# A change to a kernel

A Trainium2 kernel in Tile for eight cores. Each change is traced through the code before it is run; then its result is given, and at the end why.

## The reference

~~~python
import numpy as np
import jax
import jax.numpy as jnp
def _softmax(x, axis=-1):
    return jax.nn.softmax(x, axis=axis)
def _gelu(x):
    return jax.nn.gelu(x, approximate=True)
def _silu(x):
    return jax.nn.silu(x)
def _sigmoid(x):
    return jax.nn.sigmoid(x)
def _layernorm(x, axis=-1, eps=1e-05):
    m = jnp.mean(x, axis=axis, keepdims=True)
    v = jnp.var(x, axis=axis, keepdims=True)
    return (x - m) / jnp.sqrt(v + eps)
def _scatter_add(tgt, idx, src, axis=0):
    return tgt.at[idx].add(src)
def _segment_sum(src, seg, n):
    return jax.ops.segment_sum(src, seg, n)
kernel_name = 'mk_recurrent_d1_jaxref_r8_bebc3c'
def setup_float32(seed: int=0):
    np.random.seed(seed)
    _w = jnp.asarray
    def _L0_attn_setup():
        import jax, jax.numpy as jnp
        import numpy as np
        B, T, D, DF, K = (4, 256, 128, 2, 7)
        H = D * DF
        def _causal_dwconv(v, w, b):
            lhs = v.transpose(0, 2, 1)
            rhs = w[:, None, :]
            y = jax.lax.conv_general_dilated(lhs, rhs, window_strides=(1,), padding=[(w.shape[-1] - 1, 0)], dimension_numbers=('NCH', 'OIH', 'NCH'), feature_group_count=w.shape[0])
            return y.transpose(0, 2, 1) + b
        def _ssm(v, log_decay, mix_w, mix_b):
            decay = jax.nn.sigmoid(log_decay)
            a = jnp.broadcast_to(decay, v.shape)
            def comb(c1, c2):
                a1, b1 = c1
                a2, b2 = c2
                return (a1 * a2, b1 * a2 + b2)
            _, y = jax.lax.associative_scan(comb, (a, v), axis=1)
            return y @ mix_w + mix_b
        key = jax.random.key(0)
        ks = jax.random.split(key, 8)
        sc = 0.02
        return {'x': jax.random.normal(ks[0], (B, T, D), jnp.float32), 'norm_gamma': jnp.ones((D,), jnp.float32), 'norm_beta': jnp.zeros((D,), jnp.float32), 'in_w': jax.random.normal(ks[1], (D, 2 * H), jnp.float32) * sc, 'in_b': jnp.zeros((2 * H,), jnp.float32), 'dw_w': jax.random.normal(ks[2], (H, K), jnp.float32) * sc, 'dw_b': jnp.zeros((H,), jnp.float32), 'log_decay': jax.random.normal(ks[3], (H,), jnp.float32), 'mix_w': jax.random.normal(ks[4], (H, H), jnp.float32) * sc, 'mix_b': jnp.zeros((H,), jnp.float32), 'out_w': jax.random.normal(ks[5], (H, D), jnp.float32) * sc, 'out_b': jnp.zeros((D,), jnp.float32)}
    _L0_attn_in = _L0_attn_setup()
    def _L0_ffn_setup():
        import jax, jax.numpy as jnp
        import numpy as np
        D_MODEL = 128
        HIDDEN = 512
        NUM_EXPERTS = 8
        TOP_K = 2
        DEPTH = 12
        DEPTH_SCALE = 1.0 / np.sqrt(DEPTH)
        key = jax.random.key(0)
        k_x, k_r, k_g, k_u, k_d = jax.random.split(key, 5)
        s_in = 1.0 / np.sqrt(D_MODEL)
        s_hid = 1.0 / np.sqrt(HIDDEN)
        return {'x': jax.random.normal(k_x, (2, 256, D_MODEL), dtype=jnp.float32), 'Wr': jax.random.normal(k_r, (D_MODEL, NUM_EXPERTS), dtype=jnp.float32) * s_in, 'Wg': jax.random.normal(k_g, (NUM_EXPERTS, D_MODEL, HIDDEN), dtype=jnp.float32) * s_in, 'Wu': jax.random.normal(k_u, (NUM_EXPERTS, D_MODEL, HIDDEN), dtype=jnp.float32) * s_in, 'Wd': jax.random.normal(k_d, (NUM_EXPERTS, HIDDEN, D_MODEL), dtype=jnp.float32) * s_hid}
    _L0_ffn_in = _L0_ffn_setup()
    _d = {'L0_attn_x': _L0_attn_in['x'], 'L0_attn_norm_gamma': _L0_attn_in['norm_gamma'], 'L0_attn_norm_beta': _L0_attn_in['norm_beta'], 'L0_attn_in_w': _L0_attn_in['in_w'], 'L0_attn_in_b': _L0_attn_in['in_b'], 'L0_attn_dw_w': _L0_attn_in['dw_w'], 'L0_attn_dw_b': _L0_attn_in['dw_b'], 'L0_attn_log_decay': _L0_attn_in['log_decay'], 'L0_attn_mix_w': _L0_attn_in['mix_w'], 'L0_attn_mix_b': _L0_attn_in['mix_b'], 'L0_attn_out_w': _L0_attn_in['out_w'], 'L0_attn_out_b': _L0_attn_in['out_b'], 'L0_ffn_Wr': _L0_ffn_in['Wr'], 'L0_ffn_Wg': _L0_ffn_in['Wg'], 'L0_ffn_Wu': _L0_ffn_in['Wu'], 'L0_ffn_Wd': _L0_ffn_in['Wd']}
    _x0 = _d['L0_attn_x']
    _d['L0_attn_x'] = jax.random.normal(jax.random.fold_in(jax.random.key(0), 1), (16, 512, 128), dtype=_x0.dtype)
    del _x0
    return _d
def reference_float32(L0_attn_x, L0_attn_norm_gamma, L0_attn_norm_beta, L0_attn_in_w, L0_attn_in_b, L0_attn_dw_w, L0_attn_dw_b, L0_attn_log_decay, L0_attn_mix_w, L0_attn_mix_b, L0_attn_out_w, L0_attn_out_b, L0_ffn_Wr, L0_ffn_Wg, L0_ffn_Wu, L0_ffn_Wd):
    def _L0_attn_ref(x, norm_gamma, norm_beta, in_w, in_b, dw_w, dw_b, log_decay, mix_w, mix_b, out_w, out_b):
        import jax, jax.numpy as jnp
        import numpy as np
        B, T, D, DF, K = (4, 256, 128, 2, 7)
        H = D * DF
        def _causal_dwconv(v, w, b):
            lhs = v.transpose(0, 2, 1)
            rhs = w[:, None, :]
            y = jax.lax.conv_general_dilated(lhs, rhs, window_strides=(1,), padding=[(w.shape[-1] - 1, 0)], dimension_numbers=('NCH', 'OIH', 'NCH'), feature_group_count=w.shape[0])
            return y.transpose(0, 2, 1) + b
        def _ssm(v, log_decay, mix_w, mix_b):
            decay = jax.nn.sigmoid(log_decay)
            a = jnp.broadcast_to(decay, v.shape)
            def comb(c1, c2):
                a1, b1 = c1
                a2, b2 = c2
                return (a1 * a2, b1 * a2 + b2)
            _, y = jax.lax.associative_scan(comb, (a, v), axis=1)
            return y @ mix_w + mix_b
        res = x
        mu = x.mean(-1, keepdims=True)
        var = x.var(-1, keepdims=True)
        xn = (x - mu) * jax.lax.rsqrt(var + 1e-05) * norm_gamma + norm_beta
        u = xn @ in_w + in_b
        g, v = jnp.split(u, 2, axis=-1)
        g = jax.nn.sigmoid(g)
        v = _causal_dwconv(v, dw_w, dw_b) + _ssm(v, log_decay, mix_w, mix_b)
        y = g * v @ out_w + out_b
        return res + y
    def _L0_ffn_ref(x, Wr, Wg, Wu, Wd):
        import jax, jax.numpy as jnp
        import numpy as np
        D_MODEL = 128
        HIDDEN = 512
        NUM_EXPERTS = 8
        TOP_K = 2
        DEPTH = 12
        DEPTH_SCALE = 1.0 / np.sqrt(DEPTH)
        B, T, C = x.shape
        flat_x = x.reshape(-1, C)
        logits = flat_x @ Wr
        top_vals, top_idx = jax.lax.top_k(logits, TOP_K)
        rw = jax.nn.softmax(top_vals.astype(jnp.float32), axis=-1).astype(x.dtype)
        combine = jnp.sum(rw[..., None] * jax.nn.one_hot(top_idx, NUM_EXPERTS, dtype=x.dtype), axis=1)
        g = jnp.einsum('nc,ech->neh', flat_x, Wg)
        u = jnp.einsum('nc,ech->neh', flat_x, Wu)
        h = jax.nn.silu(g) * u
        eo = jnp.einsum('neh,ehc->nec', h, Wd) * DEPTH_SCALE
        out = jnp.einsum('ne,nec->nc', combine, eo)
        return out.reshape(B, T, C)
    x = L0_attn_x
    xn = _layernorm(x, axis=-1)
    s = _L0_attn_ref(xn, L0_attn_norm_gamma, L0_attn_norm_beta, L0_attn_in_w, L0_attn_in_b, L0_attn_dw_w, L0_attn_dw_b, L0_attn_log_decay, L0_attn_mix_w, L0_attn_mix_b, L0_attn_out_w, L0_attn_out_b)
    g = _silu(_L0_ffn_ref(xn, L0_ffn_Wr, L0_ffn_Wg, L0_ffn_Wu, L0_ffn_Wd))
    x = x + s * g
    return x
_drawn_inputs = setup_float32
def setup_float32(seed=0):
    import zlib
    import numpy as np
    out = dict(_drawn_inputs(seed))
    spreads = {'L0_attn_norm_gamma': (1.0, 0.6),
     'L0_attn_norm_beta': (0.0, 0.8),
     'L0_attn_in_b': (0.0, 0.8),
     'L0_attn_dw_b': (0.0, 2.0),
     'L0_attn_mix_b': (0.0, 2.0),
     'L0_attn_out_b': (0.0, 2.0)}
    factors = {'L0_attn_in_w': 8.0,
     'L0_attn_dw_w': 171.409,
     'L0_attn_log_decay': 8.0,
     'L0_attn_mix_w': 8.0,
     'L0_attn_out_w': 8.0}
    for name, (base, spread) in spreads.items():
        noise = np.random.default_rng([zlib.crc32(name.encode()), seed]).standard_normal(out[name].shape)
        drawn = base * np.exp(spread * noise) if base else spread * noise
        out[name] = jnp.asarray(drawn.astype(out[name].dtype))
    for name, factor in factors.items():
        out[name] = (out[name] * factor).astype(out[name].dtype)
    return out
def setup_inputs():
    return {k: jnp.asarray(v).astype(jnp.bfloat16) for k, v in setup_float32(0).items()}
def reference(**inputs):
    out = reference_float32(**{k: v.astype(jnp.float32) for k, v in inputs.items()})
    return jax.tree.map(lambda v: v.astype(jnp.bfloat16), out)
~~~

## The kernel

This version passes the check below.

~~~python
import concourse.bass as bass
import concourse.tile as tile
from concourse import mybir
from concourse.libnrt import get_dma_mask_from_physical, logical_to_physical_core_id, PhysicalAddress
from concourse.masks import make_identity, make_upper_triangular
F32 = mybir.dt.float32
BF = mybir.dt.bfloat16
I32 = mybir.dt.int32
ACT = mybir.ActivationFunctionType
OP = mybir.AluOpType
AX = mybir.AxisListType
ET = mybir.EngineType
NE, HID, T, KC = 8, 512, 512, 7
CAP = 104
EPS = 1e-5
DSCALE = float(1.0 / (12.0 ** 0.5))
def input_shard_spec():
    return {"L0_attn_x": (("core_a", "core_b", "hbm"), None, None)}
def kernel(tc, ins, outs):
    groups = [list(range(8))]
    with (
        tc.sbuf_pool(name="const", bufs=1) as cp,
        tc.sbuf_pool(name="work", bufs=3) as kp,
        tc.psum_pool(name="ps", bufs=1) as pp,
    ):
        recv = cp.tile([128, 16, 512], BF, name="recv")
        with tc.collective(replica_groups=groups, sems=4, shared_outs=[recv[:]]) as cc:
            Kern(tc, ins, outs[0], cc, recv, cp, kp, pp).run()
class Kern:
    def __init__(self, tc, ins, out, cc, recv, cp, kp, pp):
        self.tc, self.nc, self.ins, self.out = tc, tc.nc, ins, out
        self.cc, self.recv, self.cp, self.kp, self.pp = cc, recv, cp, kp, pp
    def t(self, shape, dt, name):
        return self.cp.tile(shape, dt, name=name)
    def bank(self, i):
        return self.PS[:, i, :]
    def bankb(self, i):
        return self.PS[:, i, :].bitcast(BF)[:, 0:512].rearrange("p (n c) -> p n c", n=4)
    def load(self):
        nc, ins, t = self.nc, self.ins, self.t
        S, D = nc.scalar, nc.sync
        self.X = t([128, 8, 128], BF, "X")
        for s in range(2):
            (D if s == 0 else S).dma_start(out=self.X[:, 4 * s : 4 * s + 4, :], in_=ins["L0_attn_x"][s].rearrange("(p n) c -> p n c", n=4))
        def vec(nm, k, eng):
            v = t([128, k], BF, "v_" + nm)
            eng.dma_start(out=v[:], in_=ins["L0_attn_" + nm][:].rearrange("(k p) -> p k", p=128))
            return v
        self.inw = t([128, 512], BF, "inw")
        D.dma_start(out=self.inw[:], in_=ins["L0_attn_in_w"][:, :])
        self.dww = t([128, 2, KC], BF, "dww")
        S.dma_start(out=self.dww[:], in_=ins["L0_attn_dw_w"][:, :].rearrange("(m p) k -> p m k", p=128))
        self.wr = t([128, NE], BF, "wr")
        S.dma_start(out=self.wr[:], in_=ins["L0_ffn_Wr"][:, :])
        self.gam = vec("norm_gamma", 1, D)
        self.bet = vec("norm_beta", 1, D)
        self.inb = vec("in_b", 4, D)
        self.ldc = vec("log_decay", 2, D)
        self.mxw = t([128, 2, 256], BF, "mxw")
        D.dma_start(out=self.mxw[:], in_=ins["L0_attn_mix_w"][:, :].rearrange("(m p) k -> p m k", p=128))
        self.dwb = vec("dw_b", 2, D)
        self.mxb = vec("mix_b", 2, D)
        self.ouw = t([128, 2, 128], BF, "ouw")
        D.dma_start(out=self.ouw[:], in_=ins["L0_attn_out_w"][:, :].rearrange("(m p) k -> p m k", p=128))
        self.oub = t([128, 128], BF, "oub")
        D.dma_start(out=self.oub[:], in_=ins["L0_attn_out_b"][:].partition_broadcast(128))
        self.wg, self.wu, self.wd = [], [], []
        for e in range(NE):
            a, b, d = t([128, HID], BF, f"wg{e}"), t([128, HID], BF, f"wu{e}"), t([128, 4, 128], BF, f"wd{e}")
            D.dma_start(out=a[:], in_=ins["L0_ffn_Wg"][e])
            D.dma_start(out=b[:], in_=ins["L0_ffn_Wu"][e])
            D.dma_start(out=d[:], in_=ins["L0_ffn_Wd"][e].rearrange("(p k) c -> p k c", k=4))
            self.wg.append(a)
            self.wu.append(b)
            self.wd.append(d)
    def consts(self):
        nc, t = self.nc, self.t
        G, V, S = nc.gpsimd, nc.vector, nc.scalar
        self.PS = self.pp.tile([128, 8, 512], F32, name="PS")
        self.zer = t([128, 512], BF, "zer")
        V.memset(self.zer[:], 0.0)
        wm = t([128, 1], F32, "wm")
        V.memset(wm[:], 0.0)
        S.activation(wm[:], wm[:], ACT.Silu)
        self.ones = t([128, 128], BF, "ones")
        V.memset(self.ones[:], 1.0)
        self.ident = t([128, 128], BF, "ident")
        make_identity(nc, self.ident[:])
        self.tie = t([128, NE], F32, "tie")
        G.iota(self.tie[:], [[-1, NE]], base=NE, channel_multiplier=0, allow_small_or_imprecise_dtypes=True)
        self.ltri = t([128, 128], BF, "ltri")
        make_upper_triangular(nc, self.ltri[:], 1.0, diag=False)
        self.iota = t([128, CAP, NE], BF, "iota")
        G.iota(self.iota[:], [[1, CAP], [0, NE]], base=1, channel_multiplier=0, allow_small_or_imprecise_dtypes=True)
        self.accD = t([128, 8, 128], BF, "accD")
        self.st = t([128, 8, 6], F32, "st")
        self.mv = t([128, 8, 2], F32, "mv")
        self.rr = t([128, 2, 8], F32, "rr")
        self.nmr = t([128, 8], F32, "nmr")
        self.xn1 = t([128, 8, 128], BF, "xn1")
        self.xn2 = t([128, 8, 128], BF, "xn2")
        self.xT = t([128, 8, 128], BF, "xT")
        self.sr = t([128, 8, 128], BF, "sr")
        self.xo = t([128, 8, 128], BF, "xo")
        self.G = t([128, 8, CAP, NE], BF, "G")
        self.Gw = t([128, 8, NE, CAP], BF, "Gw")
        self.GT = t([CAP, NE, 8, 128], BF, "GT")
        self.vb = [t([128, 2, T + 8], BF, f"vb{s}") for s in range(2)]
        for s in range(2):
            V.memset(self.vb[s][:, :, 0:8], 0.0)
        self.diag = t([128, 2, KC, 128], BF, "diag")
        self.dwf = t([128, 2, KC], F32, "dwf")
        self.dec = t([128, 2], F32, "dec")
        self.thd = t([128, 2], F32, "thd")
        self.cbias = t([128, 2], F32, "cbias")
        self.inws = t([128, 512], BF, "inws")
        self.ub = t([128, 4], F32, "ub")
        self.ubh = t([128, 2], F32, "ubh")
        self.cs = t([128, NE], F32, "cs")
        self.ouwh = t([128, 2, 128], BF, "ouwh")
    def mix(self, a, b):
        for i in range(max(len(a), len(b))):
            if i < len(a):
                a[i]()
            if i < len(b):
                b[i]()
    def stats(self, s):
        V = self.nc.vector
        r = range(4 * s, 4 * s + 4)
        return [lambda n=n: V.bn_stats(self.st[:, n, :], self.X[:, n, :]) for n in r] + [
            lambda n=n: V.bn_aggr(self.mv[:, n, :], self.st[:, n, :]) for n in r]
    def rstd(self, s):
        V, t = self.nc.vector, self.t
        a = slice(4 * s, 4 * s + 4)
        var = self.mv[:, a, 1]
        ve, y, w = (t([128, 2, 4], F32, f"{k}{s}") for k in ("ve", "ynr", "wnr"))
        L = [
            lambda: V.tensor_scalar(ve[:, 0, :], var, EPS, None, OP.add),
            lambda: V.tensor_scalar(ve[:, 1, :], var, 1.0 + EPS, EPS * EPS, OP.mult, OP.add),
            lambda: V.tensor_scalar(y[:].bitcast(I32), ve[:].bitcast(I32), -0.5, 1596981241.0, OP.mult, OP.add),
        ]
        for it, (ca, cb) in enumerate(((-0.703952253, 1.681914091), (-0.5, 1.5))):
            o = self.rr[:, :, a] if it == 1 else y[:]
            L += [
                lambda ca=ca: V.scalar_tensor_tensor(w[:], y[:], ca, y[:], OP.mult, OP.mult),
                lambda: V.tensor_tensor(w[:], w[:], ve[:], OP.mult),
                lambda cb=cb, o=o: V.scalar_tensor_tensor(o, w[:], cb, y[:], OP.add, OP.mult),
            ]
        return L
    def norm2(self, s):
        V = self.nc.vector
        return [lambda n=n: V.tensor_scalar(self.xn2[:, n, :], self.X[:, n, :], self.mv[:, n, 0:1], self.rr[:, 1, n : n + 1], OP.subtract, OP.mult)
                for n in range(4 * s, 4 * s + 4)]
    def nmr_(self, s):
        a = slice(4 * s, 4 * s + 4)
        self.nc.vector.scalar_tensor_tensor(self.nmr[:, a], self.mv[:, a, 0], -1.0, self.rr[:, 0, a], OP.mult, OP.mult)
    def norm1(self, n):
        self.nc.scalar.activation(self.xn1[:, n, :], self.X[:, n, :], ACT.Identity, bias=self.nmr[:, n : n + 1], scale=self.rr[:, 0, n : n + 1])
    def resid(self, s):
        a = slice(4 * s, 4 * s + 4)
        self.nc.gpsimd.tensor_tensor(self.xo[:, a, :], self.xn1[:, a, :], self.oub[:].unsqueeze(1).to_broadcast([128, 4, 128]), OP.add)
    def raw_t(self, s):
        S, P = self.nc.scalar, self.nc.tensor
        px = self.bankb(s)
        for n in range(4):
            P.transpose(px[:, n, :], self.X[:, 4 * s + n, :], self.ident[:])
        S.copy(self.xT[:, 4 * s : 4 * s + 4, :], px)
    def prep(self):
        V, S, P = self.nc.vector, self.nc.scalar, self.nc.tensor
        ps = self.bank(7)
        for j in range(4):
            P.matmul(ps[:, j : j + 1], self.inw[:, j * 128 : (j + 1) * 128], self.bet[:, 0:1], start=True, stop=True)
        P.matmul(ps[:, 8 : 8 + NE], self.ones[:], self.wr[:], start=True, stop=True)
        S.activation(self.thd[:], self.ldc[:], ACT.Tanh, scale=0.5)
        L = [
            lambda: V.tensor_tensor(self.ub[:], ps[:, 0:4], self.inb[:], OP.add),
            lambda: V.tensor_copy(self.cs[:], ps[:, 8 : 8 + NE]),
            lambda: V.tensor_scalar(self.ubh[:], self.ub[:, 0:2], 0.5, None, OP.mult),
            lambda: V.tensor_scalar(self.dec[:], self.thd[:], 0.5, 0.5, OP.mult, OP.add),
        ]
        return L
    def diags(self, m, eng):
        if eng is self.nc.scalar:
            return [lambda k=k: eng.activation(self.diag[:, m, k, :], self.ident[:], ACT.Identity, scale=self.dwf[:, m, k : k + 1]) for k in range(KC)]
        return [lambda k=k: eng.tensor_scalar(self.diag[:, m, k, :], self.ident[:], self.dwf[:, m, k : k + 1], None, OP.mult) for k in range(KC)]
    def logits(self, s):
        P = self.nc.tensor
        self.plg = self.bank(7)[:, 64:128]
        for n in range(4 * s, 4 * s + 4):
            P.matmul(self.plg[:, n * NE : n * NE + NE], self.xT[:, n, :], self.wr[:], start=True, stop=True)
    def route_tiles(self):
        t = self.t
        sh = self.sh = [128, 8, NE]
        for k in ("lg", "lg2", "eq", "o1", "o2"):
            setattr(self, k, t(sh, F32, k))
        self.A = t(sh, BF, "A")
        self.m1, self.m2, self.q = t([128, 8], F32, "m1"), t([128, 8], F32, "m2"), t([128, 8], F32, "q")
    def route(self, s):
        V = self.nc.vector
        a = slice(4 * s, 4 * s + 4)
        sh = [128, 4, NE]
        tb = self.tie[:].unsqueeze(1).to_broadcast(sh)
        lg, lg2, eq, q = self.lg[:, a, :], self.lg2[:, a, :], self.eq[:, a, :], self.q[:, a]
        plg = self.plg[:, 32 * s : 32 * s + 32].rearrange("p (n e) -> p n e", e=NE)
        def first_max(src, m, oh):
            return [
                lambda: V.tensor_reduce(m, src, AX.X, OP.max),
                lambda: V.tensor_tensor(eq, src, m.unsqueeze(2).to_broadcast(sh), OP.is_equal),
                lambda: V.tensor_tensor(eq, eq, tb, OP.mult),
                lambda: V.tensor_reduce(q, eq, AX.X, OP.max),
                lambda: V.tensor_tensor(oh, tb, q.unsqueeze(2).to_broadcast(sh), OP.is_equal),
            ]
        o1, o2 = self.o1[:, a, :], self.o2[:, a, :]
        return ([
            lambda: V.tensor_tensor(lg, self.mv[:, a, 0].unsqueeze(2).to_broadcast(sh), self.cs[:].unsqueeze(1).to_broadcast(sh), OP.mult),
            lambda: V.tensor_tensor(lg, plg, lg, OP.subtract),
        ] + first_max(lg, self.m1[:, a], o1)
            + [lambda: V.scalar_tensor_tensor(lg2, o1, -3.0e38, lg, OP.mult, OP.add)]
            + first_max(lg2, self.m2[:, a], o2)
            + [lambda: V.tensor_tensor(self.A[:, a, :], o1, o2, OP.add)])
    def place_tiles(self):
        self.pm = self.t(self.sh, BF, "pm")
        self.cw = self.t(self.sh, BF, "cw")
        self.cmx = self.t([128, 2], F32, "cmx")
        self.flag = self.t([1, 1], I32, "flag")
    def place(self, s):
        V, P = self.nc.vector, self.nc.tensor
        a = slice(4 * s, 4 * s + 4)
        A = self.A[:, a, :]
        b = self.bank(5 if s else 7)
        pos, cnt = b[:, 128:160], b[:, 160:176]
        posv = pos.rearrange("p (n e) -> p n e", e=NE)
        P.matmul(pos, self.ltri[:], A.rearrange("p n e -> p (n e)"), start=True, stop=False)
        P.matmul(posv[:, 1::2, :], self.ones[:], A[:, 0::2, :], start=False, stop=True)
        cntv = cnt.rearrange("p (n e) -> p n e", e=NE)
        P.matmul(cntv, self.ones[:], A[:, 0::2, :], start=True, stop=False)
        P.matmul(cntv, self.ones[:], A[:, 1::2, :], start=False, stop=True)
        V.scalar_tensor_tensor(self.pm[:, a, :], posv, 1.0, A, OP.add, OP.mult)
        V.tensor_reduce(self.cmx[:, s : s + 1], cnt, AX.X, OP.max)
        if s:
            V.tensor_scalar(self.flag[:], self.cmx[0:1, 0:1], self.cmx[0:1, 1:2], float(CAP), OP.max, OP.is_gt)
    def weights(self, s):
        S, G, t = self.nc.scalar, self.nc.gpsimd, self.t
        a = slice(4 * s, 4 * s + 4)
        sh = [128, 4, NE]
        df, th, w1, w2 = (t([128, 4], F32, f"{k}{s}") for k in ("df", "thw", "w1_", "w2_"))
        o1, o2 = self.o1[:, a, :], self.o2[:, a, :]
        G.tensor_tensor(df[:], self.m1[:, a], self.m2[:, a], OP.subtract)
        G.tensor_tensor(df[:], df[:], self.rr[:, 0, a], OP.mult)
        S.activation(th[:], df[:], ACT.Tanh, scale=0.5)
        G.tensor_scalar(w1[:], th[:], 0.5, 0.5, OP.mult, OP.add)
        G.tensor_scalar(w2[:], th[:], -0.5, 0.5, OP.mult, OP.add)
        G.tensor_tensor(o1, o1, w1[:].unsqueeze(2).to_broadcast(sh), OP.mult)
        G.tensor_tensor(o2, o2, w2[:].unsqueeze(2).to_broadcast(sh), OP.mult)
        G.tensor_tensor(self.cw[:, a, :], o1, o2, OP.add)
    def trn(self, s):
        S, P, t = self.nc.scalar, self.nc.tensor, self.t
        pt = self.bankb(4)
        for n in range(4):
            P.transpose(pt[:, n, :], self.xn2[:, 4 * s + n, :], self.ident[:])
        xnT = t([128, T], BF, f"xnT{s}")
        S.copy(xnT[:].rearrange("c (p n) -> c p n", n=4), pt.rearrange("c n p -> c p n"))
        return xnT
    def vproj(self, s, xnT):
        S, P = self.nc.scalar, self.nc.tensor
        for m in range(2):
            P.matmul(self.bank(2 + m), self.inws[:, 256 + m * 128 : 384 + m * 128], xnT[:], start=True, stop=True)
        return [lambda m=m: S.activation(self.vb[s][:, m, 8:], self.bank(2 + m), ACT.Identity, bias=self.ub[:, 2 + m : 3 + m]) for m in range(2)]
    def gproj(self, m, xnT, tg, i):
        S, P = self.nc.scalar, self.nc.tensor
        P.matmul(self.bank(i), self.inws[:, m * 128 : 128 + m * 128], xnT[:], start=True, stop=True)
        return lambda: S.activation(tg[:, m, :], self.bank(i), ACT.Tanh, bias=self.ubh[:, m : m + 1], scale=0.5)
    def scan(self, s):
        V, t = self.nc.vector, self.t
        sc = t([128, 2, T], BF, f"sc{s}")
        return sc, [lambda m=m: V.tensor_tensor_scan(sc[:, m, :], self.dec[:, m : m + 1].to_broadcast([128, T]), self.vb[s][:, m, 8:], 0.0, OP.mult, OP.add)
                    for m in range(2)]
    def conv(self, s, m, i):
        P = self.nc.tensor
        for k in range(KC):
            P.matmul(self.bank(i), self.diag[:, m, k, :], self.vb[s][:, m, 2 + k : 2 + k + T], start=(k == 0), stop=False)
    def mixin(self, m, i, sc):
        P = self.nc.tensor
        for q in range(2):
            P.matmul(self.bank(i), self.mxw[:, q, m * 128 : m * 128 + 128], sc[:, q, :], start=False, stop=(q == 1))
    def gate(self, m, i, tg, gv):
        self.nc.vector.scalar_tensor_tensor(gv[:, m, :], self.bank(i), self.cbias[:, m : m + 1], tg[:, m, :], OP.add, OP.mult)
    def yproj(self, s, gv, i):
        S, P = self.nc.scalar, self.nc.tensor
        py = self.bank(i)
        a = slice(4 * s, 4 * s + 4)
        P.matmul(py, self.ident[:], self.xo[:, a, :].rearrange("p n c -> p (n c)"), start=True, stop=False)
        for n in range(4):
            for m in range(2):
                P.matmul(py[:, n * 128 : n * 128 + 128], gv[:, m, n:T:4], self.ouwh[:, m, :], start=False, stop=(n == 3 and m == 1))
        return lambda: S.copy(self.sr[:, a, :], py.rearrange("p (n c) -> p n c", n=4))
    def onehot(self, n):
        V = self.nc.vector
        V.tensor_tensor(self.G[:, n], self.iota[:], self.pm[:, n, :].unsqueeze(1).to_broadcast([128, CAP, NE]), OP.is_equal)
    def wonehot(self, n):
        self.nc.gpsimd.tensor_tensor(self.Gw[:, n], self.G[:, n].rearrange("p j e -> p e j"), self.cw[:, n, :].unsqueeze(2).to_broadcast([128, NE, CAP]), OP.mult)
    def overflow(self):
        tc, nc, t, ins = self.tc, self.nc, self.t, self.ins
        V, S, P, D, G = nc.vector, nc.scalar, nc.tensor, nc.sync, nc.gpsimd
        fv = nc.values_load(self.flag[0:1, 0:1], min_val=0, max_val=1,
                            skip_runtime_bounds_check_because="a comparison writes 0 or 1")
        cwo = t([128, 8, NE], F32, "cwo")
        cwe = t([128, 8], F32, "cwe")
        x1T = t([128, 2, 4, 128], BF, "x1T")
        acc = t([128, 8, 128], F32, "accf")
        hh = t([128, 4, T], BF, "hh")
        sl = t([128, T], BF, "slo")
        a, b, d = t([128, HID], BF, "wgo"), t([128, HID], BF, "wuo"), t([128, 4, 128], BF, "wdo")
        with tc.If(fv > 0, preferred_fallthrough_block=False):
            V.scalar_tensor_tensor(cwo[:], self.pm[:], float(CAP), self.cw[:], OP.is_gt, OP.mult)
            V.memset(acc[:], 0.0)
            for s in range(2):
                p1 = self.bankb(5)
                for n in range(4):
                    P.transpose(p1[:, n, :], self.xn1[:, 4 * s + n, :], self.ident[:])
                V.tensor_copy(x1T[:, s], p1)
            with tc.For_i(0, NE) as e:
                D.dma_start(out=a[:], in_=ins["L0_ffn_Wg"][bass.ds(e, 1)].rearrange("o c h -> c (o h)"))
                D.dma_start(out=b[:], in_=ins["L0_ffn_Wu"][bass.ds(e, 1)].rearrange("o c h -> c (o h)"))
                D.dma_start(out=d[:], in_=ins["L0_ffn_Wd"][bass.ds(e, 1)].rearrange("o (p k) c -> p (o k) c", k=4))
                V.tensor_copy(cwe[:], cwo[:, :, bass.ds(e, 1)].rearrange("p n o -> p (n o)"))
                for s in range(2):
                    xr = x1T[:, s].rearrange("c n p -> c (n p)")
                    for k in range(4):
                        pg, pu = self.bank(2 * (k % 2)), self.bank(2 * (k % 2) + 1)
                        P.matmul(pg[:], a[:, k:HID:4], xr, start=True, stop=True)
                        P.matmul(pu[:], b[:, k:HID:4], xr, start=True, stop=True)
                        S.activation(sl[:], pg[:], ACT.Silu)
                        V.tensor_tensor(hh[:, k, :], pu[:], sl[:], OP.mult)
                    pe = self.bank(4)
                    for n in range(4):
                        for k in range(4):
                            P.matmul(pe[:, n * 128 : n * 128 + 128], hh[:, k, n * 128 : n * 128 + 128], d[:, k, :], start=(k == 0), stop=(k == 3))
                    for n in range(4):
                        q = 4 * s + n
                        V.scalar_tensor_tensor(acc[:, q, :], pe[:, n * 128 : n * 128 + 128], cwe[:, q : q + 1], acc[:, q, :], OP.mult, OP.add)
            V.tensor_copy(self.accD[:], acc[:])
    def gather(self, i):
        S, P = self.nc.scalar, self.nc.tensor
        p, e = divmod(i, NE)
        px = self.bank(4)[:, 0:CAP]
        for j in range(2):
            n = 2 * p + j
            P.matmul(px, self.xn1[:, n, :], self.G[:, n, :, e], start=(j == 0), stop=(j == 1))
        self.xg[i] = self.kp.tile([128, CAP], BF, name="xg")
        S.copy(self.xg[i][:], px)
    def up(self, i):
        V, S, P = self.nc.vector, self.nc.scalar, self.nc.tensor
        e = i % NE
        b = 2 * (i % 2)
        xg = self.xg.pop(i)
        pg, pu = self.bank(b)[:, 0 : 4 * CAP], self.bank(b + 1)[:, 0 : 4 * CAP]
        for ps, w in ((pg, self.wg[e]), (pu, self.wu[e])):
            for k in range(4):
                P.matmul(ps[:, k * CAP : k * CAP + CAP], w[:, k:HID:4], xg[:], start=True, stop=True)
        sl = self.kp.tile([128, 4 * CAP], BF, name="sl")
        S.activation(sl[:], pg, ACT.Silu)
        h = self.h[i] = self.kp.tile([128, 4 * CAP], BF, name="h")
        V.tensor_tensor(h[:], pu, sl[:], OP.mult)
    def down(self, i):
        S, P = self.nc.scalar, self.nc.tensor
        h = self.h.pop(i)
        pe = self.bank(7)[0:CAP, 0:128]
        for k in range(4):
            P.matmul(pe, h[:, k * CAP : k * CAP + CAP], self.wd[i % NE][:, k, :], start=(k == 0), stop=(k == 3))
        self.eo[i] = self.kp.tile([CAP, 128], BF, name="eo", bufs=6)
        S.copy(self.eo[i][:], pe)
    def gt(self, i):
        S, V, P = self.nc.scalar, self.nc.vector, self.nc.tensor
        p, e = divmod(i, NE)
        n0 = 2 * p
        pt = self.bankb(5)
        for j in range(2):
            for r in range(2):
                P.transpose(pt[0:CAP, 2 * j + r, :], self.Gw[:, n0 + r, e + j, :], self.ident[:])
        (S.copy if p == 0 else V.tensor_copy)(self.GT[:, e : e + 2, n0 : n0 + 2, :], pt[0:CAP].rearrange("p (j i) c -> p j i c", j=2))
    def scatter(self, i):
        P = self.nc.tensor
        p, e = divmod(i, NE)
        n0 = 2 * p
        acc = self.bank(6)[:, 256 * (p % 2) : 256 * (p % 2) + 256]
        if e == 0:
            P.matmul(acc, self.ident[:], self.zer[:, 0:256], start=True, stop=False)
        if e == NE - 1:
            P.matmul(acc, self.ident[:], self.accD[:, n0 : n0 + 2, :].rearrange("p n c -> p (n c)"), start=False, stop=False)
        eo = self.eo.pop(i)
        for r in range(2):
            P.matmul(acc[:, r * 128 : r * 128 + 128], self.GT[:, e, n0 + r, :], eo[:], start=False, stop=(e == NE - 1 and r == 1))
    def fin_a(self, p):
        acc = self.bank(6)[:, 256 * (p % 2) : 256 * (p % 2) + 256]
        self.sg[p] = self.t([128, 2, 128], BF, f"sg{p}")
        self.nc.scalar.activation(self.sg[p][:], acc.rearrange("p (n c) -> p n c", n=2), ACT.Silu, scale=DSCALE)
    def fin_b(self, p):
        V = self.nc.vector
        a = slice(2 * p, 2 * p + 2)
        o = self.o[p] = self.t([128, 2, 128], BF, f"o{p}")
        V.tensor_tensor(o[:], self.sr[:, a, :], self.sg[p][:], OP.mult)
        V.tensor_tensor(o[:], o[:], self.X[:, a, :], OP.add)
    def send(self, o, n0, n1, idx, last):
        tc, nc, cc, recv, out = self.tc, self.nc, self.cc, self.recv, self.out
        s, a, b = n0 // 4, n0 % 4, (n1 - 1) % 4 + 1
        eng = [ET.Pool, ET.SP] + ([ET.Activation] if last else [])
        for arm in tc.SwitchCoreId(eng):
            me = arm.logical % 8
            base = arm.logical - me
            phys0 = logical_to_physical_core_id(base, arm.node_id_4)
            if me:
                p0 = PhysicalAddress.from_phys(phys0 % 128, node_id=arm.node_id_4)
                cc.remote_dma(
                    recv[:, 2 * me + s, a * 128 : b * 128],
                    o[:].rearrange("p n c -> p (n c)"),
                    remote_sem=cc.sems[idx],
                    pid=p0.pnc,
                    routing_id=p0.rid,
                    dma_engine_mask=get_dma_mask_from_physical(int(arm) % 128, phys0 % 128),
                )
            else:
                ov = out[:, :, :].rearrange("q (p n) c -> p q n c", n=4)
                nc.sync.dma_start(out=ov[:, s, a:b, :], in_=o[:])
                if idx == 0:
                    cc.wait_entry_barrier(synchronizes=[recv[:]])
                inc = 0
                for r in range(1, 8):
                    pr = logical_to_physical_core_id(base + r, arm.node_id_4) % 128
                    inc += bin(get_dma_mask_from_physical(pr, phys0 % 128)).count("1")
                cc.wait_inc(cc.sems[idx], inc, acquire=[recv[:]])
                for eng, r0, r1 in ((nc.sync, 1, 5), (nc.scalar if last else nc.sync, 5, 8)):
                    eng.dma_start(
                        out=ov[:, 2 * r0 + s : 2 * r1 + s - 1 : 2, a:b, :],
                        in_=recv[:, 2 * r0 + s : 2 * r1 + s - 1 : 2, a * 128 : b * 128].rearrange("p q (n c) -> p q n c", c=128))
    def run(self):
        with self.tc.manual_schedule(engines={ET.PE, ET.Activation, ET.DVE, ET.Pool}):
            self.go()
    def go(self):
        V, G = self.nc.vector, self.nc.gpsimd
        def each(L):
            for f in L:
                f()
        self.load()
        self.consts()
        self.route_tiles()
        self.place_tiles()
        self.xg, self.h, self.eo, self.sg, self.o = {}, {}, {}, {}, {}
        self.warm(8)
        G.memset(self.accD[:], 0.0)
        G.tensor_copy(self.dwf[:], self.dww[:])
        gamf = self.t([128, 1], F32, "gamf")
        self.nc.scalar.copy(gamf[:], self.gam[:])
        self.nc.scalar.activation(self.inws[:], self.inw[:], ACT.Identity, scale=gamf[:, 0:1])
        each(self.stats(0))
        self.raw_t(0)
        self.raw_t(1)
        pre = self.prep()
        each(self.rstd(0))
        each(self.norm2(0))
        each(pre)
        self.nmr_(0)
        each(self.diags(0, G))
        dg1 = self.diags(1, self.nc.scalar)
        each(dg1[:3])
        self.warm(3)
        x0 = self.trn(0)
        self.logits(0)
        self.logits(1)
        self.warm(2)
        tg0, tg1 = (self.t([128, 2, T], BF, f"tg{s}") for s in range(2))
        gv0, gv1 = (self.t([128, 2, T], BF, f"gv{s}") for s in range(2))
        each(self.vproj(0, x0))
        each([self.gproj(m, x0, tg0, m) for m in range(2)])
        each(dg1[3:])
        self.conv(0, 0, 6)
        self.mix(self.route(0), self.stats(1) + self.rstd(1))
        rt1 = self.route(1)
        each(rt1[:2])
        rt1 = rt1[2:]
        self.weights(0)
        self.norm1(0)
        self.norm1(1)
        self.place(0)
        each(self.norm2(1))
        self.conv(0, 1, 5)
        x1 = self.trn(1)
        vb1 = self.vproj(1, x1)
        for n in range(2):
            self.onehot(n)
            self.wonehot(n)
        G.tensor_tensor(self.cbias[:], self.dwb[:], self.mxb[:], OP.add)
        G.tensor_scalar(self.ouwh[:], self.ouw[:], 0.5, None, OP.mult)
        self.gather(0)
        each(vb1)
        sc0, f_sc0 = self.scan(0)
        sc1, f_sc1 = self.scan(1)
        hooks = {i: [] for i in range(40)}
        def at(i, *f):
            hooks[i] += f
        def late(i, f):
            def g():
                r = f()
                hooks[i + 1].insert(0, r)
            at(i, g)
        def plus1(tg):
            return lambda: V.tensor_scalar(tg[:], tg[:], 1.0, None, OP.add)
        def wo(n):
            return [lambda: self.onehot(n), lambda: self.wonehot(n)]
        def n1(n):
            return lambda: self.norm1(n)
        def conv1(m):
            def g():
                self.conv(1, m, 5)
                self.mixin(m, 5, sc1)
                return lambda: self.gate(m, 5, tg1, gv1)
            return g
        def gp1(m):
            return lambda: self.gproj(m, x1, tg1, 5)
        at(0, f_sc0[0], n1(2))
        at(1, f_sc0[1], n1(3))
        at(2, lambda: self.mixin(0, 6, sc0), lambda: self.mixin(1, 5, sc0), plus1(tg0), lambda: self.resid(0))
        at(3, lambda: self.gate(0, 6, tg0, gv0))
        at(4, lambda: self.gate(1, 5, tg0, gv0))
        at(5, *wo(2))
        late(5, lambda: self.yproj(0, gv0, 6))
        at(6, *wo(3))
        at(7, lambda: self.nmr_(1), *rt1[:3], n1(4))
        at(8, *rt1[3:6], n1(5))
        late(9, gp1(0))
        at(9, *rt1[6:9], n1(6))
        at(10, *rt1[9:12], f_sc1[0], n1(7))
        at(11, *rt1[12:], lambda: self.place(1), lambda: self.weights(1))
        at(12, *wo(4), self.overflow)
        late(13, gp1(1))
        at(13, *wo(5))
        at(14, f_sc1[1])
        late(15, conv1(0))
        at(15, plus1(tg1), lambda: self.resid(1))
        late(17, conv1(1))
        late(19, lambda: self.yproj(1, gv1, 5))
        at(18, *wo(6))
        at(20, *wo(7))
        N = 4 * NE
        lag = lambda i: 6 if i < NE else 2
        done = 0
        for i in range(N + 2):
            if i + 1 < N:
                self.gather(i + 1)
            if i < N:
                self.up(i)
            for f in hooks[i]:
                f()
            if i in (5, 6, 7):
                self.gt(2 * (i - 5))
            if i == NE:
                self.gt(6)
            if NE <= i < N and i % 2 == 0:
                self.gt(i)
            while done < N and done + lag(done) <= i and done in self.eo:
                self.scatter(done)
                if done % NE == NE - 1 and done < N - 1:
                    p = done // NE
                    at(i + 1, lambda p=p: self.fin_a(p))
                    at(i + 9 if p < 2 else i + 2, lambda p=p: self.fin_b(p))
                    at(i + 10 if p < 2 else i + 3, lambda p=p: self.send(self.o[p], 2 * p, 2 * p + 2, p, False))
                done += 1
            if 0 <= i - 1 < N:
                self.down(i - 1)
        while done < N:
            self.scatter(done)
            done += 1
        self.fin_a(3)
        self.fin_b(3)
        self.send(self.o[3], 6, 8, 3, True)
    def warm(self, n):
        for _ in range(n):
            self.nc.tensor.matmul(self.bank(3), self.zer[:, 0:128], self.zer[:], start=True, stop=True)
~~~

## The check

Each version is built for the chip and then run in the instruction-level simulator with its race detector on. The run must end, and the outputs must be finite and agree with the reference within bounds. A version can fail by a data race, a semaphore race, a deadlock, NaN or inf, wrong values, a read of memory that it has not written, or a refusal by the build. The simulator fills memory that was never written with NaN and refuses most reads of bytes that still belong to an earlier tile. Tile gives a tile its slot at its first write; tiles of one tag take their slots in the order in which the code first writes them, while other ready work may be reordered; a deadlock over slots is found when the kernel is built.

## Change 1, to the kernel above

~~~diff
--- before.py
+++ after.py
@@ -227,7 +227,7 @@
         V, P = self.nc.vector, self.nc.tensor
         a = slice(4 * s, 4 * s + 4)
         A = self.A[:, a, :]
-        b = self.bank(5 if s else 7)
+        b = self.bank(7 if s else 4)
         pos, cnt = b[:, 128:160], b[:, 160:176]
         posv = pos.rearrange("p (n e) -> p n e", e=NE)
         P.matmul(pos, self.ltri[:], A.rearrange("p n e -> p (n e)"), start=True, stop=False)
@@ -253,19 +253,17 @@
         G.tensor_tensor(o1, o1, w1[:].unsqueeze(2).to_broadcast(sh), OP.mult)
         G.tensor_tensor(o2, o2, w2[:].unsqueeze(2).to_broadcast(sh), OP.mult)
         G.tensor_tensor(self.cw[:, a, :], o1, o2, OP.add)
-    def trn(self, s):
+    def trn(self, s, i):
         S, P, t = self.nc.scalar, self.nc.tensor, self.t
-        pt = self.bankb(4)
+        pt = self.bankb(i)
         for n in range(4):
             P.transpose(pt[:, n, :], self.xn2[:, 4 * s + n, :], self.ident[:])
         xnT = t([128, T], BF, f"xnT{s}")
-        S.copy(xnT[:].rearrange("c (p n) -> c p n", n=4), pt.rearrange("c n p -> c p n"))
-        return xnT
-    def vproj(self, s, xnT):
+        return xnT, lambda: S.copy(xnT[:].rearrange("c (p n) -> c p n", n=4), pt.rearrange("c n p -> c p n"))
+    def vproj(self, s, m, xnT, i):
         S, P = self.nc.scalar, self.nc.tensor
-        for m in range(2):
-            P.matmul(self.bank(2 + m), self.inws[:, 256 + m * 128 : 384 + m * 128], xnT[:], start=True, stop=True)
-        return [lambda m=m: S.activation(self.vb[s][:, m, 8:], self.bank(2 + m), ACT.Identity, bias=self.ub[:, 2 + m : 3 + m]) for m in range(2)]
+        P.matmul(self.bank(i), self.inws[:, 256 + m * 128 : 384 + m * 128], xnT[:], start=True, stop=True)
+        return lambda: S.activation(self.vb[s][:, m, 8:], self.bank(i), ACT.Identity, bias=self.ub[:, 2 + m : 3 + m])
     def gproj(self, m, xnT, tg, i):
         S, P = self.nc.scalar, self.nc.tensor
         P.matmul(self.bank(i), self.inws[:, m * 128 : 128 + m * 128], xnT[:], start=True, stop=True)
@@ -365,10 +363,10 @@
     def down(self, i):
         S, P = self.nc.scalar, self.nc.tensor
         h = self.h.pop(i)
-        pe = self.bank(7)[0:CAP, 0:128]
+        pe = self.bank(4)[0:CAP, 256:384]
         for k in range(4):
             P.matmul(pe, h[:, k * CAP : k * CAP + CAP], self.wd[i % NE][:, k, :], start=(k == 0), stop=(k == 3))
-        self.eo[i] = self.kp.tile([CAP, 128], BF, name="eo", bufs=6)
+        self.eo[i] = self.kp.tile([CAP, 128], BF, name="eo", bufs=10)
         S.copy(self.eo[i][:], pe)
     def gt(self, i):
         S, V, P = self.nc.scalar, self.nc.vector, self.nc.tensor
@@ -464,109 +462,114 @@
         dg1 = self.diags(1, self.nc.scalar)
         each(dg1[:3])
         self.warm(3)
-        x0 = self.trn(0)
+        x0, f = self.trn(0, 4)
+        f()
         self.logits(0)
         self.logits(1)
         self.warm(2)
         tg0, tg1 = (self.t([128, 2, T], BF, f"tg{s}") for s in range(2))
         gv0, gv1 = (self.t([128, 2, T], BF, f"gv{s}") for s in range(2))
-        each(self.vproj(0, x0))
+        each([self.vproj(0, m, x0, 2 + m) for m in range(2)])
         each([self.gproj(m, x0, tg0, m) for m in range(2)])
         each(dg1[3:])
         self.conv(0, 0, 6)
         self.mix(self.route(0), self.stats(1) + self.rstd(1))
+        self.place(0)
+        self.weights(0)
+        self.norm1(0)
+        self.norm1(1)
+        for n in range(2):
+            self.onehot(n)
+            self.wonehot(n)
         rt1 = self.route(1)
         each(rt1[:2])
         rt1 = rt1[2:]
-        self.weights(0)
-        self.norm1(0)
-        self.norm1(1)
-        self.place(0)
         each(self.norm2(1))
-        self.conv(0, 1, 5)
-        x1 = self.trn(1)
-        vb1 = self.vproj(1, x1)
-        for n in range(2):
-            self.onehot(n)
-            self.wonehot(n)
+        self.conv(0, 1, 7)
         G.tensor_tensor(self.cbias[:], self.dwb[:], self.mxb[:], OP.add)
         G.tensor_scalar(self.ouwh[:], self.ouw[:], 0.5, None, OP.mult)
         self.gather(0)
-        each(vb1)
         sc0, f_sc0 = self.scan(0)
         sc1, f_sc1 = self.scan(1)
         hooks = {i: [] for i in range(40)}
+        x1 = []
         def at(i, *f):
             hooks[i] += f
+        def now(i, f):
+            at(i, lambda: f()())
         def late(i, f):
             def g():
                 r = f()
                 hooks[i + 1].insert(0, r)
             at(i, g)
+        def trn1():
+            x, f = self.trn(1, 5)
+            x1.append(x)
+            return f
         def plus1(tg):
             return lambda: V.tensor_scalar(tg[:], tg[:], 1.0, None, OP.add)
         def wo(n):
             return [lambda: self.onehot(n), lambda: self.wonehot(n)]
         def n1(n):
             return lambda: self.norm1(n)
-        def conv1(m):
+        def mix1(m):
             def g():
-                self.conv(1, m, 5)
-                self.mixin(m, 5, sc1)
-                return lambda: self.gate(m, 5, tg1, gv1)
+                self.mixin(m, 7, sc1)
+                return lambda: self.gate(m, 7, tg1, gv1)
             return g
-        def gp1(m):
-            return lambda: self.gproj(m, x1, tg1, 5)
+        now(0, trn1)
         at(0, f_sc0[0], n1(2))
-        at(1, f_sc0[1], n1(3))
-        at(2, lambda: self.mixin(0, 6, sc0), lambda: self.mixin(1, 5, sc0), plus1(tg0), lambda: self.resid(0))
+        now(1, lambda: self.vproj(1, 0, x1[0], 5))
+        at(1, f_sc0[1], n1(3), lambda: self.resid(0))
+        now(2, lambda: self.vproj(1, 1, x1[0], 5))
+        at(2, lambda: self.mixin(0, 6, sc0), lambda: self.mixin(1, 7, sc0), plus1(tg0))
         at(3, lambda: self.gate(0, 6, tg0, gv0))
-        at(4, lambda: self.gate(1, 5, tg0, gv0))
+        now(3, lambda: self.gproj(0, x1[0], tg1, 5))
+        at(4, lambda: self.gate(1, 7, tg0, gv0))
+        now(4, lambda: self.gproj(1, x1[0], tg1, 5))
         at(5, *wo(2))
-        late(5, lambda: self.yproj(0, gv0, 6))
+        late(5, lambda: self.yproj(0, gv0, 7))
         at(6, *wo(3))
-        at(7, lambda: self.nmr_(1), *rt1[:3], n1(4))
-        at(8, *rt1[3:6], n1(5))
-        late(9, gp1(0))
-        at(9, *rt1[6:9], n1(6))
-        at(10, *rt1[9:12], f_sc1[0], n1(7))
-        at(11, *rt1[12:], lambda: self.place(1), lambda: self.weights(1))
-        at(12, *wo(4), self.overflow)
-        late(13, gp1(1))
-        at(13, *wo(5))
-        at(14, f_sc1[1])
-        late(15, conv1(0))
-        at(15, plus1(tg1), lambda: self.resid(1))
-        late(17, conv1(1))
-        late(19, lambda: self.yproj(1, gv1, 5))
+        at(6, lambda: self.nmr_(1), *rt1[:3], n1(4))
+        at(7, *rt1[3:6], n1(5))
+        at(8, *rt1[6:9], n1(6))
+        at(9, *rt1[9:], n1(7))
+        at(10, lambda: self.place(1), lambda: self.weights(1))
+        at(11, lambda: self.conv(1, 0, 7), f_sc1[0])
+        at(12, f_sc1[1], self.overflow)
+        late(13, mix1(0))
+        at(13, plus1(tg1), *wo(4))
+        at(14, *wo(5), lambda: self.resid(1))
+        at(15, lambda: self.conv(1, 1, 7))
+        late(15, mix1(1))
+        late(17, lambda: self.yproj(1, gv1, 7))
         at(18, *wo(6))
         at(20, *wo(7))
         N = 4 * NE
-        lag = lambda i: 6 if i < NE else 2
+        gts = {6: 0, 7: 2, 9: 4, 11: 6}
+        for i in range(NE, N, 2):
+            gts[i] = i
+        lag = lambda i: 7 if i < NE else 2
         done = 0
         for i in range(N + 2):
             if i + 1 < N:
                 self.gather(i + 1)
             if i < N:
                 self.up(i)
-            for f in hooks[i]:
-                f()
-            if i in (5, 6, 7):
-                self.gt(2 * (i - 5))
-            if i == NE:
-                self.gt(6)
-            if NE <= i < N and i % 2 == 0:
-                self.gt(i)
-            while done < N and done + lag(done) <= i and done in self.eo:
+            if 0 <= i - 1 < N:
+                self.down(i - 1)
+            if i in gts:
+                self.gt(gts[i])
+            while done < N and done + lag(done) <= i:
                 self.scatter(done)
                 if done % NE == NE - 1 and done < N - 1:
                     p = done // NE
                     at(i + 1, lambda p=p: self.fin_a(p))
-                    at(i + 9 if p < 2 else i + 2, lambda p=p: self.fin_b(p))
-                    at(i + 10 if p < 2 else i + 3, lambda p=p: self.send(self.o[p], 2 * p, 2 * p + 2, p, False))
+                    at(i + 2 + (p == 1) * 2, lambda p=p: self.fin_b(p))
+                    at(i + 3 + (p == 1) * 2, lambda p=p: self.send(self.o[p], 2 * p, 2 * p + 2, p, False))
                 done += 1
-            if 0 <= i - 1 < N:
-                self.down(i - 1)
+            for f in hooks[i]:
+                f()
         while done < N:
             self.scatter(done)
             done += 1
~~~

### Trace

1. Hunks in diff order.
- `place`: s=0 moves from bank 7 to bank 4, s=1 from bank 5 to bank 7, columns 128:176.
- `trn` takes a bank and returns its copy as a lambda. `vproj` handles one m in bank i.
- `down`: output moves from bank 7 to `self.bank(4)[0:CAP, 256:384]`; tag `eo` goes from 6 to 10 slots.
- `go` prologue: `place(0)`, `weights(0)` and the first one-hots come earlier; `conv(0, 1, 7)` replaces bank 5; s=1 transpose and projections move into hooks 0 to 4 on bank 5.
- Hooks: `now` is new; `yproj` runs in bank 7; `conv(1, m, 7)` is split from `mix1(m)`.
- Loop: order becomes gather, up, down, gt, scatter, hooks; lag 7 for the first group; the test `done in self.eo` is dropped; `fin_b` and `send` come earlier.

2. What kind of fault can a bank move cause? PS is one tile, so Tile orders cross-engine accesses to a bank. What it cannot repair is a `start=True` that lands inside another open accumulation group: the Trainium skill's PSUM page says `first_mm` clears bits over the whole 2 KiB bank and written quadrants, after which an open group's next matmul overwrites. Each bank therefore needs its groups listed in PE order, which manual scheduling fixes to program order.

3. Bank 7. `prep` writes columns 0:16, read by `each(pre)`. `logits` writes 64:128, read by route(0), and by `rt1[1]` in `each(rt1[:2])`, printed before `self.conv(0, 1, 7)`. The conv opens a group with stop=False.
- The group closes at hook 2, `self.mixin(1, 7, sc0)`. PE work between: gather(0..3), up(0..2), down(0..1), trn(1), vproj(1); banks 0 to 5 only. No start on bank 7.
- `gate(1, 7, tg0, gv0)` reads at hook 4; `yproj(0, gv0, 7)` starts at hook 5, with its copy first in hook 6.
- `place(1)` at hook 10 starts after that copy. Its DVE readers sit inside `place`, so conv(1,0,7) at hook 11 is ordered after them.
- conv(1,0,7) stays open from 11 to 13, with overflow at 12. Overflow uses banks 0 to 4 and `bankb(5)`. Then mixin at 13, gate first in hook 14.
- At 15, conv(1,1,7) and its mixin run together, gate at 16, yproj at 17, copy at 18.
No start falls inside an open group here.

4. Bank 6. conv(0,0,6) is opened in the prologue and closed at hook 2, gate at hook 3. The first scatter comes at i=7, since `done + lag(done) <= i` with lag 7. `yproj` no longer uses bank 6. Scatter groups run one p after another; the start of p=1 clears bits only after the p=0 stop, and data stays.

5. Bank 4. trn(0) is copied out by `f()` at once. place(0) writes 128:176 and its readers are in `place`. gather(0) then writes 0:104. In the loop gather emits both its matmuls consecutively and down its four consecutively, so a `start` of one meets only a stopped group of the other. Their evacuations are ACT copies, ordered by the bank dependency. Does 256:384 stay in the bank? Yes, 512 fp32 columns.

6. Bank 5: trn(1) hook 0, vproj(1) hooks 1 and 2, gproj(1) hooks 3 and 4, each evacuated at once by `f()()`. gt(0) is at i=6, so nothing overlaps a group.

7. Is x1 available? `now(0, trn1)` appends to x1 when hook 0 runs; `x1[0]` is evaluated in lambdas at hook 1 and later. xn2 for s=1 was written by `each(self.norm2(1))`. vb[1] is filled at hooks 1 and 2, before the conv and scan at 11. tg1 is filled at 3 and 4; plus1(tg1) at 13 precedes the gate at 14.

8. Scans: f_sc0 at hooks 0 and 1, mixin at 2. f_sc1 at 11 and 12, mixin at 13 reads both q. `resid(0)` at hook 1 follows n1(3); `resid(1)` at 14 follows n1(7) at 9. yproj therefore reads written xo.

9. Routing for s=1: the list has 2+5+1+5+1 = 14 entries, 12 after trimming; hooks 6 to 9 take 3 each. nmr_(1) precedes n1(4) in hook 6. place and weights come at 10, wo(4), wo(5) at 13 and 14; gather(16) is at i=15. wo(2), wo(3) at 5 and 6 precede gather(8) at i=7. wo(6), wo(7) at 18 and 20 precede gather(24) at 23.

10. GT before scatter. gts: 6→0, 7→2, 9→4, 11→6, and 8→8, 10→10 onward.
- scatter(0) at 7 needs gt(0) at 6; scatter(2) at 9 needs gt(2) at 7; scatter(4) at 11 needs gt(4) at 9; scatter(6) at 13 needs gt(6) at 11.
- At i=14 done=7 passes, then lag falls to 2 and 8 to 12 follow. scatter(12) needs gt(12), run at i=12. eo[12] came from down(12) at i=13.
- scatter(15) at 17, gt(14) at 14.
- Last: down(31) at i=32, scatter(31) at i=33, the final trip. The dropped membership test is covered because down(i-1) now precedes scatter and done ≤ i-2.
gt(8) at 8 reads Gw[2], Gw[3] from hooks 5 and 6.

11. Slots of `eo`: before scatter(0) at i=7, tiles 0 to 6 are live; at i=14, 7 to 13, seven tiles. down(10) at i=11 reuses slot 0, whose scatter was at 7. With 10 slots there is no cycle. Growth is 4×256 B per partition, small.

12. accD: overflow at the end of i=12 writes it, scatter(7) reads it at 14. pm, cw and flag are complete from hook 10.

13. Final stages. p=0: fin_a at 15, fin_b 16, send 17; sr(0) exists from hook 6. p=1 ends at 17: fin_a 18, fin_b 21, send 22. At i=18 scatter(16) starts the low half while p=1 lies in the high half, unread until hook 18; only bits are cleared. p=2 ends at 25, fin_b at 27, with sr(1) copied at 18.

14. Send 0 at 17 now precedes Pool's `wonehot(6)` and `wonehot(7)`. Can core 0's waiting block the gang? Which engine `wait_inc` uses is not printed. Even if Pool waited, the other cores' p=0 sends depend on their own work, and core 0's entry into the collective precedes everything. That costs time, not a cycle. Sends keep order 0 to 3, each with its own `cc.sems[idx]`; overflow's SP transfers precede all.

15. Weighing: no group is broken, no read precedes its write, no slot cycle appears. The riskiest new access is the group left open in bank 7 from `conv(0, 1, 7)` to hook 2; it is kept clear of `down`, now using `self.bank(4)[0:CAP, 256:384]`. The remaining doubt is the earlier send ahead of Pool work. The forecast is a pass.

Verdict before the run: it passes the check (chance of passing: 90 in 100).

### Result

The version passed the check.

## Why change 1 passed

A near version gave wrong values:

~~~text
AssertionError: relative error 4.137512e-01 > 2e-2
assert 0.4137511967866273 < 0.02
~~~

From that version to this one:

~~~diff
--- before.py
+++ after.py
@@ -496,4 +496,6 @@
         def at(i, *f):
             hooks[i] += f
+        def now(i, f):
+            at(i, lambda: f()())
         def late(i, f):
             def g():
@@ -516,14 +518,14 @@
                 return lambda: self.gate(m, 7, tg1, gv1)
             return g
-        late(0, trn1)
+        now(0, trn1)
         at(0, f_sc0[0], n1(2))
-        late(1, lambda: self.vproj(1, 0, x1[0], 5))
+        now(1, lambda: self.vproj(1, 0, x1[0], 5))
         at(1, f_sc0[1], n1(3), lambda: self.resid(0))
-        late(2, lambda: self.vproj(1, 1, x1[0], 5))
+        now(2, lambda: self.vproj(1, 1, x1[0], 5))
         at(2, lambda: self.mixin(0, 6, sc0), lambda: self.mixin(1, 7, sc0), plus1(tg0))
         at(3, lambda: self.gate(0, 6, tg0, gv0))
-        late(3, lambda: self.gproj(0, x1[0], tg1, 5))
+        now(3, lambda: self.gproj(0, x1[0], tg1, 5))
         at(4, lambda: self.gate(1, 7, tg0, gv0))
-        late(4, lambda: self.gproj(1, x1[0], tg1, 5))
+        now(4, lambda: self.gproj(1, x1[0], tg1, 5))
         at(5, *wo(2))
         late(5, lambda: self.yproj(0, gv0, 7))
@@ -537,6 +539,6 @@
         at(12, f_sc1[1], self.overflow)
         late(13, mix1(0))
-        at(13, *wo(4))
-        at(14, *wo(5), plus1(tg1), lambda: self.resid(1))
+        at(13, plus1(tg1), *wo(4))
+        at(14, *wo(5), lambda: self.resid(1))
         at(15, lambda: self.conv(1, 1, 7))
         late(15, mix1(1))
~~~

The place that could most easily break is the gate of the second sequence. `late(13, mix1(0))` runs its matmuls at hook 13 and puts `gate(0, 7, tg1, gv1)` at the front of hook 14, through `hooks[i + 1].insert(0, r)`. `gate` multiplies by `tg1`, which must already hold tanh plus 1, because the sigmoid is formed as 0.5 times that sum, with the 0.5 folded into `ouwh`. `at(13, plus1(tg1), *wo(4))` puts the addition one hook earlier, so the vector engine issues it first.

In the near version the addition stood in `at(14, *wo(5), plus1(tg1), ...)`. The inserted gate ran ahead of it, so the m = 0 half of `gv1` was made from bare tanh. The m = 1 gate, at hook 16, still saw the sum. Tile keeps a read before a later write in the traced order, so nothing raced: the values were finite, with relative error 4.137512e-01.

The exchange of `late` for `now` does not explain the message. With `late`, each evacuation still came first in the next hook, ahead of the next writer of bank 5 and of the first reader of its result.

The deciding rule is the order of the calls in the code. The kernel before the change was safe because `plus1(tg1)` stood at hook 15 and the first gate at 16.

On a chip. No chip run of this version is shown, and a pass in the simulator leaves that open.

The trace in hindsight. The forecast was right. Step 7 decided it: "plus1(tg1) at 13 precedes the gate at 14" is exactly the order that the near version lacked, though step 15 named the bank 7 group as the riskiest access instead. Recounted, the hooks, lags, 14 routing entries and seven live `eo` tiles agree with the code. One detail of step 3 is false: "banks 0 to 5 only" leaves out `mixin(0, 6, sc0)`, which writes bank 6 in hook 2 just before `mixin(1, 7, sc0)` closes the group; that no start falls on bank 7 still holds. Step 1's "`fin_b` and `send` come earlier" holds for p = 0 and 1 only, since the offsets for p = 2 are unchanged.

Step 14 left open which engine `wait_inc` uses. By default it executes nothing and holds no engine; later accesses of `recv` wait, so the earlier send cannot block Pool through it.

To carry over. When deferred calls are moved between hooks, write out each hook's final list, including what is inserted at its front, and check that every in-place update such as `plus1(tg1)` comes before the first reader that needs the updated value.
